# A change to a kernel

A Trainium2 kernel in raw Bass. Each change is traced through the code before it is run; then its result is given, and at the end why.

## The inputs

From the reference program:

~~~python
kernel_name = 'mk_gnn_preln_d1_gnn_r32_d9c630'
~~~

The reference program's inputs, by name, type and shape:

~~~text
x: float32 [500, 256]
src: int32 [16500]
dst: int32 [16500]
edge_attr_128: float32 [16500, 128]
edge_weight: float32 [16500]
L0_gnn_w1: float32 [256, 64]
L0_gnn_b1: float32 [64]
L0_gnn_kw1: float32 [128, 32]
L0_gnn_kb1: float32 [32]
L0_gnn_kw2: float32 [32, 4160]
L0_gnn_kb2: float32 [4160]
L0_gnn_w2: float32 [64, 256]
L0_gnn_b2: float32 [256]
L0_gnn_g_in: float32 [256]
L0_gnn_be_in: float32 [256]
L0_gnn_m_in: float32 [256]
L0_gnn_v_in: float32 [256]
L0_gnn_g_msg: float32 [64]
L0_gnn_be_msg: float32 [64]
L0_gnn_m_msg: float32 [64]
L0_gnn_v_msg: float32 [64]
L0_gnn_g_upd: float32 [64]
L0_gnn_be_upd: float32 [64]
L0_gnn_m_upd: float32 [64]
L0_gnn_v_upd: float32 [64]
L0_gnn_g_out: float32 [256]
L0_gnn_be_out: float32 [256]
L0_gnn_m_out: float32 [256]
L0_gnn_v_out: float32 [256]
~~~

## The kernel

This version passes the check below. Parts that the changes do not touch are left out, as marked.

~~~python
import concourse.bass as bass
from concourse import mybir
from contextlib import ExitStack
N, D, E, H, KH, DE = 500, 256, 16500, 64, 32, 128
P = 128
TILES = -(-E // P)
QT = 4
HT = QT // 2
GQ = 4
GT = QT * GQ
GROUPS = TILES // GT
assert TILES == GROUPS * GT + 1
FQUADS = GROUPS * GQ
QUADS = FQUADS + 1
PAIRS = 2 * FQUADS + 1
HALVES = 4
WIN = 2 * HALVES
C1 = KH + 1
RW = HALVES * C1
TW = RW + WIN
ODD_B, MAIN, EVEN_B = 0, 2, C1 + 2
CA = EVEN_B + 2
AW = N // 2 + HALVES - 1
NC, NP = 4, N // 4
SETTLED = 5
UPD_PART = 3
UPDATES = 6
SWEEPS = -(-N // WIN)
LEAD = 3
SPEC = 2
BEFORE = LEAD + 1
EDGE_STEPS = BEFORE + GROUPS - LEAD
SLOTS = LEAD + 1
FULL_NP = 112
AM_SPLIT = CA // 2
K_EVEN, K_ODD, K_BLOCKS = C1, C1 + 1, C1 + 2
K_PARTS = (0, 9, 18, 27, K_BLOCKS)
UPD_STEPS = 1 + (C1 + 1) // 2
WARM_FRONT = 28
K_LOADS = 16 * (len(K_PARTS) - 1)
YQ_BEFORE = LEAD * GQ + 1
SRC_PARTS = (GQ, GQ, 2 * GQ, 2 * GQ, 2 * GQ)
SRC_BEHIND = (LEAD, LEAD + 2, LEAD + 3)
assert sum(SRC_PARTS) == FQUADS
BN_EPS = LN_EPS = 1e-5
MID = (WIN - 1) / 2
SETS = 6
IN, MSG, UPD, OUT = slice(0, 2), 2, 3, slice(4, 6)
COLS = 5 * SETS + 1
PARAMS = 2 * H + KH + COLS + TILES + P + NC + H
def gnn_kernel(nc, x, src_row, src_first, src_dst, params, ea_t, kmat, w2t, out):
    fp32, bf16, i16, i32, u32 = (mybir.dt.float32, mybir.dt.bfloat16, mybir.dt.int16, mybir.dt.int32,
                                 mybir.dt.uint32)
    ALU = mybir.AluOpType
    ACT = mybir.ActivationFunctionType
    AX = mybir.AxisListType
    ds = bass.ds
    table_t = nc.dram_tensor("m_table", (2 * N + 1, H), fp32)
    halves = table_t.ap()
    table = halves.rearrange("r (k one) -> (r k) one", one=1)
    with ExitStack() as ctx:
        def sb(name, shape, dt=fp32):
            return ctx.enter_context(nc.sbuf_tensor(name, shape, dt))
        def pb(name, shape, dt=fp32):
            return ctx.enter_context(nc.psum_tensor(name, shape, dt))
        def sem(name):
            return ctx.enter_context(nc.semaphore(name))
        xs = sb("xs", [NP, 2, 2, D])
        srcx = sb("srcx", [P, SPEC * HT * P], i16)
        srcb = sb("srcb", [P, FQUADS * HT * P], i16)
        ends = sb("ends", [P, 3, TILES], i32)
        srce, dste, tile_i = ends[:, 0, :], ends[:, 1, :], ends[:, 2, :]
        ea = sb("ea", [P, LEAD + 1, GT * P])
        ea_last = sb("ea_last", [P, P])
        prm = sb("prm", [P, PARAMS])
        last = PARAMS - H
        w1s, kw1s, colp, we, ident, pcols, pair_sum = (prm[:, a:b] for a, b in (
            (0, 2 * H),
            (2 * H, 2 * H + KH),
            (2 * H + KH, 2 * H + KH + COLS),
            (last - P - NC - TILES, last - P - NC),
            (last - P - NC, last - NC),
# ... lines 83 to 90 left out
        nt = sb("nt", [P, SETS])
        scl = sb("scl", [P, SETS])
        bia = sb("bia", [P, SETS])
        w2e = sb("w2e", [P, D])
        shift = sb("shift", [P, D])
        diag = sb("diag", [P, 2, 2, P])
        ones_wide = sb("ones_wide", [P, P])
        yr = sb("yr", [P, 2, QT * P])
        zero = sb("zero", [P, 1])
        st = sb("st", [NP, NC, 6])
# ... lines 101 to 118 left out
        base = sb("base", [P, TILES])
        half_f = sb("half_f", [1, TILES - 1 + GT])
        half_i = sb("half_i", [1, TILES - 1 + GT], i32)
        rel = sb("rel", [P, TILES])
        step_i = sb("step_i", [P, TILES], i32)
# ... lines 124 to 126 left out
        worst = sb("worst", [P, 1])
        bad = sb("bad", [P, 1])
        back_in = sb("back_in", [P, TILES - SETTLED * GT])
        late = sb("late", [P, 1])
        ones = sb("ones", [P, 1])
        root_of_one = sb("root_of_one", [P, 1])
        flag = sb("flag", [1, 1], i32)
# ... lines 134 to 147 left out
        pf = pb("pf", [P, 2, 512])
        pr = pb("pr", [P, 2, 512])
        pa = pb("pa", [P, 4, 512])
        ld = {k: sem("ld_" + k) for k in ("x", "first", "src0", "src1", "src2", "src3", "src4", "ends", "k", "w2", "prm",
                                          "ea_last")}
# ... lines 153 to 185 left out
        y_rectified = sem("y_rectified")
        y_turned = sem("y_turned")
        edge_taken = sem("edge_taken")
# ... lines 189 to 202 left out
        diag_ready = sem("diag_ready")
# ... lines 204 to 209 left out
        block = ctx.enter_context(nc.Block())
        def y_bank(number):
            return pa[:, 2, :] if number == 1 else pr[:, 0, :]
        def out_bank(rows):
            return pf[0:NP, 1 - rows, rows * D:(rows + 1) * D] if rows < 2 else pa[0:NP, rows, 0:D]
        def load_flag(eng):
            eng.wait_ge(flag_ready, 1)
            return eng.value_load(flag[0:1, 0:1], min_val=0, max_val=P)
# ... lines 218 to 237 left out
        def _(sp):
            sp.dma_start(xs[full], x_rows[full]).then_inc(ld["x"], 16)
            sp.dma_start(prm[:], params).then_inc(ld["prm"], 16)
            half = GT * P // 2
            def load_src(part):
                cols = slice(sum(SRC_PARTS[:part]) * HT * P, sum(SRC_PARTS[:part + 1]) * HT * P)
                sp.dma_start(srcb[:, cols], src_row[:, cols].to_broadcast([P, SRC_PARTS[part] * HT * P])
                             ).then_inc(ld[f"src{part}"], 16)
            for i in range(2 * LEAD):
                if i == 2:
                    sp.dma_start(srcx[:], src_first.to_broadcast([P, SPEC * HT * P])).then_inc(ld["first"], 16)
                    load_src(0)
                sp.dma_start(ea[:, i // 2, i % 2 * half:(i % 2 + 1) * half],
                             ea_t[:, i * half:(i + 1) * half]).then_inc(ea_pre[i], 16)
            sp.dma_start(ea_last[:], ea_t[:, (TILES - 1) * P:]).then_inc(ld["ea_last"], 16)
            sp.dma_start(w2t_s[:].rearrange("p a k -> p (a k)"), w2t).then_inc(ld["w2"], 16)
            load_src(1)
            sp.wait_ge(zeros_ready, 1)
            sp.dma_start(halves[2 * N:2 * N + 1], mtab[0:1, 0, 0:H]).then_inc(end_sent, 16)
            sp.wait_ge(table_sent, 32)
            sp.dma_start(ea[:, LEAD, :], ea_t[:, LEAD * GT * P:(LEAD + 1) * GT * P]).then_inc(ea_in[0], 16)
            load_src(2)
            for g in range(LEAD + 1, GROUPS):
                sp.wait_ge(y_made, YQ_BEFORE + (g - LEAD) * GQ)
                sp.dma_start(ea[:, g % SLOTS, :], ea_t[:, g * GT * P:(g + 1) * GT * P]).then_inc(ea_in[g - LEAD], 16)
                blocks = slice(K_PARTS[g - SLOTS], K_PARTS[g - SLOTS + 1])
                sp.dma_start(kbd[:, blocks, :], kmat[:, blocks, :]).then_inc(ld["k"], 16)
                if g in SRC_BEHIND:
                    load_src(2 + SRC_BEHIND.index(g))
# ... lines 267 to 271 left out
        def _(pool):
            nc.gpsimd.memset(am[:, 0:AM_SPLIT, :], 0.0).then_inc(cleared, 1)
            def step(ins):
                done[0] += 1
                ins.then_inc(index_step, 1)
                pool.wait_ge(index_step, done[0])
            done = [0]
            pool.wait_ge(ld["ends"], 16)
            pool.wait_ge(odd_ready, 1)
            step(nc.gpsimd.tensor_tensor(base_i[:], tile_i, tpar_i, ALU.subtract))
# ... lines 282 to 289 left out
            nc.gpsimd.tensor_scalar(half_f[:, 0:SETTLED * GT], base[0:1, 0:SETTLED * GT], 0.5, None, ALU.mult)
            step(nc.gpsimd.tensor_scalar(half_f[:, SETTLED * GT:TILES], base[0:1, SETTLED * GT:], 0.5, float(NP),
                                         ALU.mult, ALU.max))
            nc.gpsimd.tensor_copy(half_i[:], half_f[:]).then_inc(ids_ready, 1)
            pool.wait_ge(ids_ready, 1)
            def sweep(s):
                p0 = s * PAIRS
                first_sweep = isinstance(s, int)
                if first_sweep:
                    pool.wait_ge(end_sent, 16)
                    pool.wait_ge(table_sent, 32)
                for qi in range(SPEC if first_sweep else 0, QUADS):
                    slot, t0 = qi % GQ, qi * QT
                    if qi >= GQ:
# ... lines 304 to 306 left out
                    if not first_sweep:
                        pool.sem_inc(gather_may_start, 1)
                    for t in range(HT if qi < FQUADS else 1):
                        pool.indirect_dma_start(
                            out=sg[:, slot, t, :], out_offset=None, in_=table,
# ... lines 312 to 317 left out
        def _(act):
            act.dma_start(xs[rest], x_rows[rest]).then_inc(ld["x"], 16)
            act.dma_start(ends[:], src_dst).then_inc(ld["ends"], 16)
            act.wait_ge(ones_ready, 1)
            nc.scalar.activation(root_of_one[:], ones[:], ACT.Sqrt)
            nc.scalar.copy(am[:, AM_SPLIT:, :], zero[:].unsqueeze(2).to_broadcast([P, CA - AM_SPLIT, AW])
                           ).then_inc(cleared, 1)
            def rectify(number, quads, buf, bank, parts=P, width=QT * P):
                act.wait_ge(y_made, quads)
                nc.scalar.activation(buf[0:parts, 0:width], bank[0:parts, 0:width], ACT.Relu,
                                     bias=kb1c[0:parts]).then_inc(y_rectified, 1)
            def store_r(t0, number, tiles=GT):
                act.wait_ge(y_turned, number + 1)
                if tiles == GT:
                    nc.scalar.copy(rsb[:, ds(t0, GT), :].rearrange("p (j i) c -> p i j c", i=QT),
                                   pr[:, 1, :].rearrange("p (i j c) -> p i j c", i=QT, j=GQ)).then_inc(edge_taken, 1)
                else:
                    nc.scalar.copy(rsb[:, t0, :], pr[:, 1, 0:KH]).then_inc(edge_taken, 1)
            act.wait_ge(stats_ready, 1)
            nc.scalar.activation(lsd[:], lv[:], ACT.Sqrt).then_inc(roots_ready, 1)
            act.wait_ge(stats_ready, 2)
            nc.scalar.activation(sd[:], var[:], ACT.Sqrt).then_inc(roots_ready, 1)
            act.wait_ge(ld["prm"], 16)
            def node_numbers(pair):
                at = slice(2 * pair, 2 * pair + 2)
                nc.scalar.copy(nid[:, at, :], pcols[:, at].unsqueeze(2).to_broadcast([P, 2, HT * P])).then_inc(nid_ready, 1)
            node_numbers(0)
            act.wait_ge(scales_ready, 1)
            for c in range(NC - 1):
                nc.scalar.activation(h[:, c, :], xs[:, c // 2, c % 2, :], ACT.Relu, scale=lrs[:, c:c + 1],
                                     bias=lnb[:, c:c + 1]).then_inc(h_ready, 1)
            node_numbers(1)
            act.wait_ge(scales_ready, 2)
            act.wait_ge(hT_ready, 1)
            for a in range(2):
                nc.scalar.activation(lit[:, a, :], pf[:, a, 0:N], ACT.Relu, scale=scl[:, a:a + 1],
                                     bias=bia[:, a:a + 1]).then_inc(li_ready, 1)
            act.wait_ge(z_ready, 1)
            nc.scalar.activation(mt[:], pa[:, 0, 0:N // 2], ACT.Relu, scale=scl[:, MSG:MSG + 1],
                                 bias=bia[:, MSG:MSG + 1]).then_inc(mt_ready, 1)
            rectify(0, GQ, yr[:, 0], y_bank(0))
            act.wait_ge(mT_again, 1)
            mp = pa[0:NP, 3, 0:NC * H].rearrange("p (c k) -> p c k", k=H)
            nc.scalar.copy(mtab[:, :, H:P], mp).then_inc(mtab_ready, 1)
            act.wait_ge(mtab_ready, 1)
            for part in (full, rest):
                act.dma_start(table_rows[part], mtab_rows[part]).then_inc(table_sent, 16)
            rectify(1, 2 * GQ, yr[:, 1], y_bank(1))
            store_r(0, 0)
            def sweep(s):
                f0, p0, t0 = s * FQUADS, s * PAIRS, s * TILES
                first_sweep = isinstance(s, int)
                def take_r(tile, qi, slot, tiles=QT, first=False):
                    if not first:
                        act.wait_ge(back_done, p0 + 2 * (qi - 3))
                    nc.scalar.copy(rq[:, slot, 0:tiles, 0:KH], rsb[:, ds(tile, tiles), :]).then_inc(r_ready, 1)
                def place_messages(qi, tile, pq, first=False):
                    act.wait_ge(front_done, f0 + (qi + 1))
                    if not first:
                        act.wait_ge(back_done, p0 + 2 * (qi - 1))
                    if first_sweep and isinstance(qi, int) and qi < SPEC:
                        for t in range(HT):
                            for b in range(2):
                                nc.scalar.activation(sg[:, qi, t, b * H:(b + 1) * H], pf[:, pq, (HT + t) * H:(HT + t + 1) * H],
                                                     ACT.Copy, scale=par[:, qi * QT + t:qi * QT + t + 1, b])
                    for t in range(HT):
                        for b in range(2):
                            ins = nc.scalar.activation(sm[:, pq, t, b, :], pf[:, pq, t * H:(t + 1) * H], ACT.Copy,
                                                       scale=par[:, ds(tile + t, 1), b])
                    ins.then_inc(sm_ready, 1)
                    if first_sweep and isinstance(qi, int) and qi == SPEC:
                        nc.scalar.copy(w2e[:], pf[:, pq, D:2 * D]).then_inc(w2e_ready, 1)
                    if first_sweep and isinstance(qi, int) and qi == SPEC + 1:
                        nc.scalar.copy(shift[:], pf[:, pq, D:2 * D]).then_inc(shift_ready, 1)
                    if first_sweep and isinstance(qi, int) and qi == SPEC + 2:
                        nc.scalar.copy(flag[:], pf[0:1, pq, D - 1:D]).then_inc(flag_ready, 1)
                def group(g, first=False, last=False, edge=False, early=False):
                    act.wait_ge(edge_taken, 2 if early else g - 1 + BEFORE if edge else EDGE_STEPS)
                    for q in range(GQ):
                        qi, tile = g * GQ + q, g * GT + q * QT
                        if not (last and q == GQ - 1):
                            place_messages(qi + 1, tile + QT + HT, (q + 1) % 2, first and q == 0)
                        if not (last and q == GQ - 1):
                            take_r(tile + 2 * QT, qi + 2, (q + 2) % GQ, 1 if last and q == GQ - 2 else QT,
                                   first and q < 2)
                        if early and q == 0:
                            rectify(LEAD, YQ_BEFORE, yr[:, 1], y_bank(LEAD), KH, P)
                            store_r((LEAD - 1) * GT, LEAD - 1)
                        if early and q == 1:
                            store_r(TILES - 1, LEAD, 1)
                        if edge and q == 2:
                            act.wait_ge(y_turned, g - 1 + BEFORE)
                            rectify(g - 1 + BEFORE, g * GQ + YQ_BEFORE, yr[:, 1], y_bank(0))
                        if edge and q == GQ - 1:
                            store_r(g * GT + (LEAD - 1) * GT, g - 1 + BEFORE)
                act.wait_ge(edge_taken, 1 if first_sweep else EDGE_STEPS)
                for q in range(2):
                    take_r(q * QT, q, q, first=True)
                place_messages(0, HT, 0, first=True)
                if first_sweep:
                    for a in range(2):
                        for j, v in enumerate((scl, bia)):
                            ins = nc.scalar.activation(diag[:, j, a, :], ident, ACT.Copy, scale=v[:, 4 + a:5 + a])
                    ins.then_inc(diag_ready, 1)
                    rectify(2, 3 * GQ, yr[:, 0], y_bank(2))
                    store_r(GT, 1)
                group(0, first=True, early=first_sweep)
                if first_sweep:
                    with act.Fori(1, GROUPS - LEAD + 1) as g:
                        group(g, edge=True)
                    with act.Fori(GROUPS - LEAD + 1, GROUPS - 1) as g:
                        group(g)
                else:
                    with act.Fori(1, GROUPS - 1) as g:
                        group(g)
                group(GROUPS - 1, last=True)
            act.wait_ge(ids_ready, 1)
            sweep(0)
            missed = load_flag(act)
            def ending():
                for c in range(2):
                    act.wait_ge(u_done, c + 1)
                    nc.scalar.copy(usum[:, c], pr[:, :, c * P:c * P + NP]).then_inc(halves_copied, 1)
                    act.wait_ge(halves_summed, c + 1)
                    nc.scalar.activation(updt[:, c * NP:(c + 1) * NP], pf[:, c, 0:NP], ACT.Relu,
                                         scale=scl[:, UPD:UPD + 1], bias=bia[:, UPD:UPD + 1]).then_inc(updt_ready, 1)
                for c in range(2):
                    act.wait_ge(out_ready, 2 * c + 2)
                    act.dma_start(out_rows_of[rest, c], outs[rest, c]).then_inc(out_sent, 16)
            finish(act, missed, sweep, ending)
        @block.vector
        def _(dve):
            done = [0]
            def step(ins):
                done[0] += 1
                ins.then_inc(dv, 1)
                dve.wait_ge(dv, done[0])
            def inverse_root(r, s, v, t):
                step(nc.vector.reciprocal(r, s))
                step(nc.vector.scalar_tensor_tensor(out=t, in0=r, scalar=-0.5, in1=r, op0=ALU.mult, op1=ALU.mult))
                step(nc.vector.tensor_tensor(t, t, v, ALU.mult))
                step(nc.vector.scalar_tensor_tensor(out=r, in0=t, scalar=1.5, in1=r, op0=ALU.add, op1=ALU.mult))
            nc.vector.memset(idle[:], 0.0).then_inc(idle_ready, 1)
            nc.vector.memset(zero[:], 0.0)
            nc.vector.memset(ones[:], 1.0).then_inc(ones_ready, 1)
            nc.vector.memset(ones_wide[:], 1.0)
            nc.vector.memset(mtab[:], 0.0).then_inc(zeros_ready, 1)
            nc.vector.memset(half_f[:], 0.0)
            step(nc.vector.memset(rq[:], 0.0))
            nc.vector.memset(rq[:, :, :, KH:C1], 1.0)
            dve.wait_ge(ld["x"], 32)
            for c in range(NC):
                ins = nc.vector.bn_stats(st[:, c, :], xs[:, c // 2, c % 2, :])
# ... lines 471 to 474 left out
            nc.vector.tensor_scalar_add(lv[:], mv[:, :, 1], LN_EPS).then_inc(stats_ready, 1)
            dve.wait_ge(ld["prm"], 16)
            nc.vector.tensor_scalar_add(var[:], colp[:, 3 * SETS:4 * SETS], BN_EPS).then_inc(stats_ready, 1)
            dve.wait_ge(ld["ends"], 16)
            nc.vector.tensor_single_scalar(odd[:], ends[:, 1:3, :], 1, op=ALU.bitwise_and).then_inc(odd_ready, 1)
            dve.wait_ge(roots_ready, 1)
# ... lines 481 to 490 left out
            inverse_root(rs[:], sd[:], var[:], nt[:])
            step(nc.vector.tensor_tensor(scl[:], colp[:, 0:SETS], rs[:], ALU.mult))
            step(nc.vector.tensor_tensor(nt[:], colp[:, 2 * SETS:3 * SETS], colp[:, 4 * SETS:5 * SETS], ALU.subtract))
            step(nc.vector.tensor_tensor(nt[:], nt[:], scl[:], ALU.mult))
            nc.vector.tensor_tensor(bia[:], colp[:, SETS:2 * SETS], nt[:], ALU.subtract).then_inc(scales_ready, 1)
            def slot_weights():
                for a in range(HALVES):
                    for b in range(2):
                        ins = nc.vector.scalar_tensor_tensor(out=wsel[:, :, b, a], in0=rel[:],
                                                             scalar=float(2 * a + b), in1=we[:],
                                                             op0=ALU.is_equal, op1=ALU.mult)
                return ins
            def half_weights():
                return nc.vector.tensor_tensor(wa[:], wsel[:, :, 0, :], wsel[:, :, 1, :], ALU.add)
            def make_m3():
                dve.wait_ge(mT_ready, 1)
                mp = pa[0:NP, 1, 0:NC * H].rearrange("p (c k) -> p c k", k=H)
                nc.vector.tensor_copy(m3[:, :, 0, :], mp).then_inc(m3_ready, 1)
                dve.wait_ge(m3_ready, 1)
                step(nc.vector.tensor_tensor(mrem[:], mp, m3[:, :, 0, :], ALU.subtract))
                nc.vector.tensor_copy(m3[:, :, 1, :], mrem[:]).then_inc(m3_ready, 1)
                dve.wait_ge(m3_ready, 2)
                step(nc.vector.tensor_tensor(mrem2[:], mrem[:], m3[:, :, 1, :], ALU.subtract))
                nc.vector.tensor_copy(m3[:, :, 2, :], mrem2[:]).then_inc(m3_ready, 1)
            def mark_far():
                step(nc.vector.tensor_scalar_add(off[:], rel[:], -MID))
                step(nc.vector.tensor_tensor(off[:], off[:], off[:], ALU.mult))
                step(nc.vector.reduce_max(worst[:], off[:], AX.X))
            def mark_misses():
                nc.vector.tensor_scalar(back_in[:], base[:, SETTLED * GT:], float(2 * NP), None, ALU.is_lt)
                step(nc.vector.tensor_scalar(bad[:], worst[:], MID * MID + 0.5, None, ALU.is_gt))
                step(nc.vector.reduce_max(late[:], back_in[:], AX.X))
                nc.vector.tensor_tensor(bad[:], bad[:], late[:], ALU.max).then_inc(bad_ready, 1)
            regs = [dve.alloc_register(f"half{t}") for t in range(GT + 1)]
            def sweep(s):
                f0, q0, p0, a0 = s * FQUADS, s * QUADS, s * PAIRS, s * TILES
                first_sweep = isinstance(s, int)
                def one_hot(qi, slot, chunks=range(NC), first=False):
                    if chunks[0] == 0 and not first:
                        dve.wait_ge(front_done, f0 + (qi - 3))
                    n, at = len(chunks), slice(chunks[0], chunks[-1] + 1)
                    ins = nc.vector.tensor_tensor(
                        oh[:, slot, at, :],
                        srcb[0:NP, ds(qi * (HT * P), HT * P)].unsqueeze(1).to_broadcast([NP, n, HT * P]),
                        nid[0:NP, at, :], ALU.is_equal)
                    if chunks[-1] == NC - 1:
                        ins.then_inc(onehot_ready, 1)
                def outer(t0, qi, q, h, tiles=HT, first=False):
                    if h == 0:
                        dve.wait_ge(r_ready, q0 + (qi + 1))
                    if not first:
                        dve.wait_ge(back_done, p0 + 2 * (qi - 2) + (h + 1))
                    at = slice(h * HT, h * HT + tiles)
                    nc.vector.tensor_tensor(
                        rhs[:, q % 2, at], rq[:, q % GQ, at, 0:C1].unsqueeze(3).to_broadcast([P, tiles, C1, HALVES]),
                        wa[:, ds(t0 + h * HT, tiles), :].unsqueeze(2).to_broadcast([P, tiles, C1, HALVES]),
                        ALU.mult).then_inc(rhs_ready, 1)
                def load_places(t0):
                    dve.reg_load(regs[:], half_i[0:1, ds(t0, GT + 1)])
                def places(first, tiles=QT):
                    return [dve.snap(r, min_val=0, max_val=AW - HALVES) for r in regs[first:first + tiles]]
                def add(place, qi, q, t, first=False):
                    if t % HT == 0:
                        dve.wait_ge(back_done, p0 + 2 * qi + (t // HT + 1))
                    if not (first and t == 0 and first_sweep):
                        dve.wait_ge(added, a0 + QT * qi + t)
                    blocks = slice(ODD_B, EVEN_B) if t % 2 else slice(MAIN, CA)
                    win = am[:, blocks, ds(place, HALVES)]
                    got = pa[:, 2 * (q % 2) + t // HT, t % HT * TW:(t % HT + 1) * TW]
                    nc.vector.tensor_tensor(win, win, got.rearrange("p (c a) -> p c a", a=HALVES),
                                            ALU.add).then_inc(added, 1)
                def group(g, first=False, last=False):
                    for q in range(GQ):
                        qi, t0 = g * GQ + q, g * GT + q * QT
                        outers = 2 if not last or q < GQ - 2 else 1 if q == GQ - 2 else 0
                        at = places(q * QT)
                        if q == GQ - 1 and not last:
                            load_places(g * GT + GT)
                        for t in range(QT):
                            add(at[t], qi, q, t, first and q == 0)
                            if t % HT == 0 and t // HT < outers:
                                outer(t0 + 2 * QT, qi + 2, q + 2, t // HT, HT if outers == 2 else 1)
                            if t % HT == 1 and not last:
                                one_hot(qi + GQ, q, range(t - 1, t + 1))
                        if first and first_sweep and q == 0:
                            mark_far()
                        if first and first_sweep and q == 1:
                            mark_misses()
                def extra_one_hot(q):
                    nc.vector.tensor_tensor(
                        ohx[:, q], srcx[0:NP, q * HT * P:(q + 1) * HT * P].unsqueeze(1).to_broadcast([NP, NC, HT * P]),
                        nid[0:NP], ALU.is_equal).then_inc(extra_ready, 1)
                def add_shift(c):
                    dve.wait_ge(shift_ready, 1)
                    nc.vector.tensor_tensor(xs[:, c], xs[:, c], shift[0:NP].unsqueeze(1).to_broadcast([NP, 2, D]), ALU.add
                                            ).then_inc(xb_ready, 1)
                def first_outers(q):
                    for h in range(2):
                        outer(q * QT, q, q, h, first=True)
                if first_sweep:
                    dve.wait_ge(places_ready, 1)
                    step(slot_weights())
                    dve.wait_ge(nid_ready, 2)
                    dve.wait_ge(ld["first"], 16)
                    dve.wait_ge(ld["src0"], 16)
                    one_hot(0, 0, first=True)
                    extra_one_hot(0)
                    make_m3()
                    step(half_weights())
                    one_hot(1, 1, first=True)
                    extra_one_hot(1)
                    for q in range(2):
                        first_outers(q)
                    one_hot(2, 2, first=True)
                    dve.wait_ge(ids_ready, 1)
                    load_places(0)
                    one_hot(3, 3, first=True)
                    dve.wait_ge(ld["src1"], 16)
                    dve.wait_ge(cleared, 2)
                else:
                    for q in range(GQ):
                        one_hot(q, q, first=True)
                    for q in range(2):
                        first_outers(q)
                    load_places(0)
                group(0, first=True)
                if first_sweep:
                    add_shift(0)
                for part in range(2, len(SRC_PARTS)):
                    if first_sweep:
                        dve.wait_ge(ld[f"src{part}"], 16)
                    with dve.Fori(2 * part - 3, 2 * part - 1) as g:
                        group(g)
                    if first_sweep and part == 2:
                        add_shift(1)
                group(GROUPS - 1, last=True)
                add(places(GT, 1)[0], FQUADS, GQ, 0)
                dve.wait_ge(added, a0 + TILES)
            sweep(0)
            dve.sem_inc(sweep_done, 1)
            missed = load_flag(dve)
            def ending():
                dve.wait_ge(xb_ready, 2)
                for c in range(NC):
                    dve.wait_ge(out_mm, c + 1)
                    nc.vector.tensor_tensor(outs[:, c // 2, c % 2, :], xs[:, c // 2, c % 2, :],
                                            out_bank(c), ALU.add).then_inc(out_ready, 1)
# ... lines 638 to 660 left out
            dve.end_ifs()
        @block.tensor
        def _(pe):
            def edge_quad(j, ea_quad, bank, width=QT * P):
                nc.tensor.matmul(bank[j * KH:(j + 1) * KH, 0:width], kw1s, ea_quad, start=True, stop=True,
                                 tile_position=(0, j * KH)).then_inc(y_made, 1)
            def turn(number, buf, parts=P, tiles=QT):
                pe.wait_ge(y_rectified, number + 1)
                if not isinstance(number, int) or number > 0:
                    pe.wait_ge(edge_taken, number)
                for i in range(tiles):
                    ins = nc.tensor.transpose(pr[:, 1, i * P:i * P + parts], buf[0:parts, i * P:(i + 1) * P],
                                              ident[0:parts, 0:parts])
                ins.then_inc(y_turned, 1)
            def early_quads(g, quads):
                for j in quads:
                    if j % 2 == 0:
                        pe.wait_ge(ea_pre[2 * g + j // 2], 16)
                    edge_quad(j, ea[:, g, j * QT * P:(j + 1) * QT * P], y_bank(g))
            def keep_busy(times, bank):
                for i in range(times):
                    nc.tensor.matmul(bank, idle[:, 0:P], idle[:], start=True, stop=True)
            pe.wait_ge(idle_ready, 1)
            keep_busy(WARM_FRONT, pa[:, 3, :])
            pe.wait_ge(ld["prm"], 16)
            for i, c in enumerate((0, 1, NC - 1, 2)):
                if c == NC - 1:
                    pe.wait_ge(h_last_ready, 1)
                else:
                    pe.wait_ge(h_ready, c + 1)
                at = (c % 2 * 2 + c // 2) * NP
                for a in range(2):
                    ins = nc.tensor.transpose(pf[:, a, at:at + NP], h[:, c, a * P:(a + 1) * P],
                                              ident[0:NP, 0:NP])
            ins.then_inc(hT_ready, 1)
            for a in range(2):
                pe.wait_ge(li_ready, a + 1)
                for b in range(2):
                    ins = nc.tensor.matmul(pa[b * H:(b + 1) * H, 0, 0:N // 2], w1s[:, a * H:(a + 1) * H],
                                           lit[:, a, b * (N // 2):(b + 1) * (N // 2)], start=a == 0, stop=a == 1,
                                           tile_position=(0, b * H))
            ins.then_inc(z_ready, 1)
            early_quads(0, range(GQ))
            def turn_m(bank):
                for i in range(2):
                    ins = nc.tensor.transpose(bank[0:NP, i * P:(i + 1) * P], mt[:, i * NP:(i + 1) * NP], ident)
                return ins
            pe.wait_ge(mt_ready, 1)
            turn_m(pa[:, 1, :]).then_inc(mT_ready, 1)
            turn_m(pa[:, 3, :]).then_inc(mT_again, 1)
            early_quads(1, range(GQ))
            turn(0, yr[:, 0])
            def out_layer_scale():
                pe.wait_ge(diag_ready, 1)
                pe.wait_ge(ld["w2"], 16)
                for a in range(2):
                    nc.tensor.matmul(pf[:, SPEC % 2, D + a * P:D + (a + 1) * P], w2t_s[:, a, :], diag[:, 0, a, :],
                                     start=True, stop=True)
            def out_layer_shift():
                for a in range(2):
                    nc.tensor.matmul(pf[:, (SPEC + 1) % 2, D + a * P:D + (a + 1) * P], ones_wide[:], diag[:, 1, a, :],
                                     start=True, stop=True)
            def count_misses():
                pe.wait_ge(bad_ready, 1)
                nc.tensor.matmul(pf[0:1, SPEC % 2, D - 1:D], bad[:], ones[:], start=True, stop=True)
            def update(half, steps):
                nodes = slice(half * NP, (half + 1) * NP)
                into = slice(half * P, half * P + NP)
                for i in steps:
                    if i == 0:
                        for b in range(2):
                            for j, (k0, at) in enumerate(((K_EVEN, EVEN_B), (K_ODD, ODD_B))):
                                ins = nc.tensor.matmul(pr[j * H:(j + 1) * H, b, into], kbd[:, k0, :], am[:, at + b, nodes],
                                                       start=True, stop=False, tile_position=(0, j * H))
                    else:
                        for j in range(2):
                            c = 2 * (i - 1) + j
                            if c < C1:
                                for b in range(2):
                                    rows = slice(b * H, (b + 1) * H)
                                    ins = nc.tensor.matmul(pr[j * H:(j + 1) * H, b, into], kbd[rows, c, :],
                                                           am[rows, MAIN + c, nodes], start=False, stop=c >= C1 - 2,
                                                           tile_position=(b * H, j * H))
                return ins
            def sweep(s):
                f0, q0, p0 = s * FQUADS, s * QUADS, s * PAIRS
                first_sweep = isinstance(s, int)
                def front(qi, slot, first=False):
                    pe.wait_ge(onehot_ready, f0 + (qi + 1))
                    if not first:
                        pe.wait_ge(sm_ready, f0 + (qi - 1))
                    pq = slot % 2
                    spec = first_sweep and isinstance(qi, int) and qi < SPEC
                    if spec:
                        pe.wait_ge(extra_ready, qi + 1)
                    if first_sweep and isinstance(qi, int) and qi == SPEC + 2:
                        pe.wait_ge(w2e_ready, 1)
                        count_misses()
                    if first_sweep and isinstance(qi, int) and qi == SPEC + 3:
                        pe.wait_ge(shift_ready, 1)
                    if first_sweep and isinstance(qi, int) and qi == SPEC + 4:
                        pe.wait_ge(flag_ready, 1)
                    if first_sweep and isinstance(qi, int) and qi == SPEC:
                        out_layer_scale()
                    if first_sweep and isinstance(qi, int) and qi == SPEC + 1:
                        out_layer_shift()
                    for part in range(3):
                        if first_sweep and first:
                            pe.wait_ge(m3_ready, part + 1)
                    for t in range(QT if spec else HT):
                        made = oh[:, slot] if t < HT else ohx[:, qi]
                        for c in range(NC):
                            for part in range(3):
                                ins = nc.tensor.matmul(pf[:, pq, t * H:(t + 1) * H],
                                                       made[:, c, t % HT * P:(t % HT + 1) * P], m3[:, c, part, :],
                                                       start=c == 0 and part == 0, stop=c == NC - 1 and part == 2)
                    ins.then_inc(front_done, 1)
                def back(g, qi, q, tiles=QT, first=False):
                    pq, slot = q % 2, q % GQ
                    for h in range(-(-tiles // HT)):
                        n = min(tiles, HT)
                        if h == 0:
                            visits = (g + 1) * (16 * HT) if tiles == QT else GROUPS * 16 * HT + 16
                            visits -= 16 * HT if slot < SPEC else 0
                            if first_sweep and qi < SPEC:
                                pe.wait_ge(sm_ready, qi + 1)
                            else:
                                pe.wait_ge(gathered[slot], s * (GROUPS * 16 * HT + 16 * (slot == 0)) + visits)
                            pe.wait_ge(r_ready, q0 + (qi + 1))
                        else:
                            pe.wait_ge(sm_ready, f0 + (qi + 1))
                        pe.wait_ge(rhs_ready, p0 + 2 * qi + (h + 1))
                        if not first:
                            pe.wait_ge(added, s * TILES + QT * (qi - 2) + (h + 1) * HT)
                        bank = pa[:, 2 * pq + h, :]
                        for i in range(n):
                            messages = sg[:, slot, i, :] if h == 0 else sm[:, pq, i].rearrange("p b k -> p (b k)")
                            at = i * (RW + 2 * WIN)
                            nc.tensor.matmul(bank[:, at:at + RW], messages,
                                             rhs[:, pq, h * HT + i].rearrange("p c a -> p (c a)"),
                                             start=True, stop=True)
                        nc.tensor.matmul(bank[:, RW:RW + n * WIN],
                                         rq[:, slot, h * HT:(h + 1) * HT, :].rearrange("p t c -> p (t c)"),
                                         wsel[:, ds(g * GT + (q * QT + h * HT), n), :, :]
                                         .rearrange("p t b a -> p (t b a)"),
                                         start=True, stop=True).then_inc(back_done, 1)
                def group(g, first=False, last=False, edge=False, updates=False, early=False):
                    for q in range(GQ):
                        qi = g * GQ + q
                        if not (last and q == GQ - 1):
                            front(qi + 1, (q + 1) % GQ, first=first and q == 0)
                        if early and q == 0:
                            pe.wait_ge(y_rectified, LEAD)
                            pe.wait_ge(ld["ea_last"], 16)
                            edge_quad(0, ea_last[:], y_bank(LEAD), P)
                            turn(LEAD - 1, yr[:, (LEAD - 1) % 2])
                        if early and q == 1:
                            turn(LEAD, yr[:, 1], KH, 1)
                        if edge and q == 1:
                            pe.wait_ge(y_rectified, g - 1 + BEFORE)
                            pe.wait_ge(ea_in[g - 1], 16)
                            for j in range(GQ):
                                edge_quad(j, ea[:, (g - 1 + LEAD) % SLOTS, j * QT * P:(j + 1) * QT * P], y_bank(0))
                        if edge and q == GQ - 1:
                            turn(g - 1 + BEFORE, yr[:, 1])
                        back(g, qi, q, first=first and q < 2)
                        part = (g - SETTLED - 1) * GQ + q if updates else -1
                        part = -1 if part >= UPDATES else part
                        if part == 0:
                            pe.wait_ge(added, SETTLED * GT)
                            pe.wait_ge(edge_taken, EDGE_STEPS)
                            pe.wait_ge(ld["k"], K_LOADS)
                        if part >= 0:
                            ins = update(0, range(part * UPD_PART, (part + 1) * UPD_PART))
                            if part == UPDATES - 1:
                                ins.then_inc(first_half_made, 1)
                if first_sweep:
                    pe.wait_ge(y_rectified, 1)
                    early_quads(2, range(GQ))
                front(0, 0, first=True)
                if first_sweep:
                    turn(1, yr[:, 1])
                group(0, first=True, early=first_sweep)
                if first_sweep:
                    for g in range(1, SETTLED):
                        group(g, edge=True)
                    for g in range(SETTLED, GROUPS):
                        group(g, last=g == GROUPS - 1, edge=g <= GROUPS - LEAD, updates=True)
                else:
                    with pe.Fori(1, GROUPS - 1) as g:
                        group(g)
                    group(GROUPS - 1, last=True)
                back(GROUPS - 1, FQUADS, GQ, 1)
            def redo_first_half():
                update(0, range(UPD_STEPS)).then_inc(first_half_made, 1)
                pe.wait_ge(first_half_made, 2)
            def out_rows(c):
                pe.wait_ge(updt_ready, c + 1)
                for b in range(2):
                    nc.tensor.matmul(out_bank(2 * c + b), updt[b * H:(b + 1) * H, c * NP:(c + 1) * NP],
                                     w2e[b * H:(b + 1) * H, :], start=True, stop=True).then_inc(out_mm, 1)
            def sum_halves(c):
                pe.wait_ge(halves_copied, c + 1)
                if c:
                    pe.wait_ge(out_ready, 2)
                for b in range(2):
                    ins = nc.tensor.matmul(pf[b * H:(b + 1) * H, c, 0:NP], pair_sum, usum[:, c, b, :],
                                           start=True, stop=True, tile_position=(0, b * H))
                ins.then_inc(halves_summed, 1)
            def ending():
                pe.wait_ge(first_half_made, 1)
                pe.sem_inc(u_done, 1)
                sum_halves(0)
                out_rows(0)
                pe.wait_ge(sweep_done, 1)
                update(1, range(UPD_STEPS)).then_inc(u_done, 1)
                sum_halves(1)
                out_rows(1)
# ... lines 879 to 881 left out
def kernel(x, src, dst, edge_attr_128, edge_weight, **params):
# ... lines 883 to 899 left out
    cols += [none, none, twice(p["b1"]), none, p["b2"][:P], p["b2"][P:], np.tile(p["kb1"], GQ)]
# ... lines 901 to 906 left out
    arrays = {
        "x": np.asarray(x),
        "src_row": low(src)[:FQUADS * QT * P].reshape(FQUADS, 2, HT * P)[:, 1].reshape(1, -1),
        "src_first": low(src)[:SPEC * QT * P].reshape(SPEC, 2, HT * P)[:, 0].reshape(1, -1),
        "src_dst": np.stack([src.reshape(TILES, P).T, dst.reshape(TILES, P).T,
                             np.broadcast_to(dst[None, ::P], (P, TILES))], axis=1),
        "params": np.concatenate([p["w1"].reshape(2, P, H).transpose(1, 0, 2).reshape(P, 2 * H), p["kw1"],
# ... lines 914 to 916 left out
                                  np.tile(np.eye(H, dtype=np.float32), (2, 1))], axis=1),
# ... lines 918 to 922 left out
    args = [nc.dram_tensor(k, v.shape, mb.dt.from_np(v.dtype), kind="ExternalInput").ap() for k, v in arrays.items()]
    args.append(nc.dram_tensor("out_x", (N, D), mb.dt.float32, kind="ExternalOutput").ap())
# ... lines 925 to 928 left out
~~~

## The check

Each version is built for the chip and then run in the instruction-level simulator with its race detector on. The run must end, and the outputs must be finite and agree with the reference within bounds. A version can fail by a data race, a semaphore race, a deadlock, NaN or inf, wrong values, a read of memory that it has not written, or a refusal by the build. The simulator fills memory that was never written with NaN and refuses most reads of bytes that still belong to an earlier tile.

## Change 1, to the kernel above

~~~diff
--- before.py
+++ after.py
@@ -27,7 +27,7 @@
 UPDATES = 6
 SWEEPS = -(-N // WIN)
 LEAD = 3
-SPEC = 2
+SPEC = 3
 BEFORE = LEAD + 1
 EDGE_STEPS = BEFORE + GROUPS - LEAD
 SLOTS = LEAD + 1
@@ -389,10 +389,9 @@
                         nc.scalar.copy(w2e[:], pf[:, pq, D:2 * D]).then_inc(w2e_ready, 1)
                     if first_sweep and isinstance(qi, int) and qi == SPEC + 1:
                         nc.scalar.copy(shift[:], pf[:, pq, D:2 * D]).then_inc(shift_ready, 1)
-                    if first_sweep and isinstance(qi, int) and qi == SPEC + 2:
                         nc.scalar.copy(flag[:], pf[0:1, pq, D - 1:D]).then_inc(flag_ready, 1)
                 def group(g, first=False, last=False, edge=False, early=False):
-                    act.wait_ge(edge_taken, 2 if early else g - 1 + BEFORE if edge else EDGE_STEPS)
+                    act.wait_ge(edge_taken, 1 if early else g - 1 + BEFORE if edge else EDGE_STEPS)
                     for q in range(GQ):
                         qi, tile = g * GQ + q, g * GT + q * QT
                         if not (last and q == GQ - 1):
@@ -401,9 +400,16 @@
                             take_r(tile + 2 * QT, qi + 2, (q + 2) % GQ, 1 if last and q == GQ - 2 else QT,
                                    first and q < 2)
                         if early and q == 0:
+                            rectify(2, 3 * GQ, yr[:, 0], y_bank(2))
+                            store_r(GT, 1)
+                            for a in range(2):
+                                for j, v in enumerate((scl, bia)):
+                                    ins = nc.scalar.activation(diag[:, j, a, :], ident, ACT.Copy, scale=v[:, 4 + a:5 + a])
+                            ins.then_inc(diag_ready, 1)
                             rectify(LEAD, YQ_BEFORE, yr[:, 1], y_bank(LEAD), KH, P)
                             store_r((LEAD - 1) * GT, LEAD - 1)
                         if early and q == 1:
+                            act.wait_ge(edge_taken, 2)
                             store_r(TILES - 1, LEAD, 1)
                         if edge and q == 2:
                             act.wait_ge(y_turned, g - 1 + BEFORE)
@@ -414,13 +420,6 @@
                 for q in range(2):
                     take_r(q * QT, q, q, first=True)
                 place_messages(0, HT, 0, first=True)
-                if first_sweep:
-                    for a in range(2):
-                        for j, v in enumerate((scl, bia)):
-                            ins = nc.scalar.activation(diag[:, j, a, :], ident, ACT.Copy, scale=v[:, 4 + a:5 + a])
-                    ins.then_inc(diag_ready, 1)
-                    rectify(2, 3 * GQ, yr[:, 0], y_bank(2))
-                    store_r(GT, 1)
                 group(0, first=True, early=first_sweep)
                 if first_sweep:
                     with act.Fori(1, GROUPS - LEAD + 1) as g:
@@ -602,6 +601,7 @@
                     for q in range(2):
                         first_outers(q)
                     one_hot(2, 2, first=True)
+                    extra_one_hot(2)
                     dve.wait_ge(ids_ready, 1)
                     load_places(0)
                     one_hot(3, 3, first=True)
@@ -722,7 +722,7 @@
                                      start=True, stop=True)
             def count_misses():
                 pe.wait_ge(bad_ready, 1)
-                nc.tensor.matmul(pf[0:1, SPEC % 2, D - 1:D], bad[:], ones[:], start=True, stop=True)
+                nc.tensor.matmul(pf[0:1, (SPEC + 1) % 2, D - 1:D], bad[:], ones[:], start=True, stop=True)
             def update(half, steps):
                 nodes = slice(half * NP, (half + 1) * NP)
                 into = slice(half * P, half * P + NP)
@@ -755,15 +755,14 @@
                         pe.wait_ge(extra_ready, qi + 1)
                     if first_sweep and isinstance(qi, int) and qi == SPEC + 2:
                         pe.wait_ge(w2e_ready, 1)
-                        count_misses()
                     if first_sweep and isinstance(qi, int) and qi == SPEC + 3:
                         pe.wait_ge(shift_ready, 1)
-                    if first_sweep and isinstance(qi, int) and qi == SPEC + 4:
                         pe.wait_ge(flag_ready, 1)
                     if first_sweep and isinstance(qi, int) and qi == SPEC:
                         out_layer_scale()
                     if first_sweep and isinstance(qi, int) and qi == SPEC + 1:
                         out_layer_shift()
+                        count_misses()
                     for part in range(3):
                         if first_sweep and first:
                             pe.wait_ge(m3_ready, part + 1)
@@ -809,13 +808,6 @@
                         qi = g * GQ + q
                         if not (last and q == GQ - 1):
                             front(qi + 1, (q + 1) % GQ, first=first and q == 0)
-                        if early and q == 0:
-                            pe.wait_ge(y_rectified, LEAD)
-                            pe.wait_ge(ld["ea_last"], 16)
-                            edge_quad(0, ea_last[:], y_bank(LEAD), P)
-                            turn(LEAD - 1, yr[:, (LEAD - 1) % 2])
-                        if early and q == 1:
-                            turn(LEAD, yr[:, 1], KH, 1)
                         if edge and q == 1:
                             pe.wait_ge(y_rectified, g - 1 + BEFORE)
                             pe.wait_ge(ea_in[g - 1], 16)
@@ -824,6 +816,13 @@
                         if edge and q == GQ - 1:
                             turn(g - 1 + BEFORE, yr[:, 1])
                         back(g, qi, q, first=first and q < 2)
+                        if early and q == 0:
+                            pe.wait_ge(y_rectified, LEAD)
+                            pe.wait_ge(ld["ea_last"], 16)
+                            edge_quad(0, ea_last[:], y_bank(LEAD), P)
+                            turn(LEAD - 1, yr[:, (LEAD - 1) % 2])
+                        if early and q == 1:
+                            turn(LEAD, yr[:, 1], KH, 1)
                         part = (g - SETTLED - 1) * GQ + q if updates else -1
                         part = -1 if part >= UPDATES else part
                         if part == 0:
~~~

### Trace

1. The hunks in order.
 - `SPEC` 2 to 3: sizes `srcx`, `src_first`, the Pool loop start, the `gathered` counts and the `pf` bank parities.
 - `place_messages`: the `flag` copy joins the `shift` copy at `SPEC + 1`.
 - ACT `group`: the early wait on `edge_taken` goes from 2 to 1. `rectify(2)`, `store_r(GT, 1)` and the `diag` block enter q 0, and a wait for 2 enters q 1. The old block before `group(0)` goes.
 - DVE: `extra_one_hot(2)`.
 - PE: `count_misses` uses bank `(SPEC + 1) % 2` and runs in front(4). The `flag_ready` wait joins front(6). The last edge quad, turn(2) and turn(3) move behind `back`.

2. Constants: TILES = 129, GT = 16, GROUPS = 8, FQUADS = 32. `srcx` holds 3*256 columns. The host slices `low(src)[:1536].reshape(3, 2, 256)[:, 0]`, giving 768 values, which matches the DMA width. `srcx` grows by 512 bytes per partition. The declaration of `ohx` is left out, so its extent for index 2 is not guessed at.

3. Does quad 2 have all of its speculative operands? DVE issues `one_hot(2, 2)` and then `extra_one_hot(2)`, reading `srcx[:, 512:768]` after `ld["first"]` and `nid` after `nid_ready` 2. Its increment takes `extra_ready` to 3. front(2) waits for `extra_ready` 3 and `onehot_ready` 3, then writes `pf` bank 0, columns 0 to 255.

4. Can front(2) collide with ACT reading bank 0 for quad 0? front(2) waits for `sm_ready` 1. That increment sits on the last activation of `place_messages(0)`, behind the speculative ones. ACT is a strict FIFO queue per the Trainium skill's PSUM page, and all those reads precede the signalling instruction. front(4) likewise waits for `sm_ready` 3, the last activation of quad 2. Banks are free at both writes.

5. Who supplies `sg[:, 2]`? `place_messages(2)` is called in `group(0)` at q = 1 with the integer 2, so it takes the speculative branch and writes both halves of t = 0 and 1. `back` with qi = 2 waits for `sm_ready` 3. Pool starts at qi = 3. For slot 2 in group 1, `visits` = 2*32 - 32 = 32, equal to the two gathers of quad 6. In group 7 it is 224, seven rounds. A second sweep adds 256 and asks 256 + 32 - 32 = 256 at group 0; the semaphore holds 224 and reaches 256 after its first round. Slot 3 keeps 32 at group 0, and quad 3 is gathered. The Pool reuse wait for qi >= GQ is left out; slot 2 is now in the position slots 0 and 1 had.

6. The output-layer pieces by quad.
 - front(3): `out_layer_scale` writes bank 1, columns 256 to 511, after `diag_ready`. `place_messages(3)` has pq 1 and copies `w2e`. front(5) waits for `w2e_ready` before reusing bank 1.
 - front(4): `out_layer_shift` writes bank 0, columns 256 to 511. `count_misses` writes bank 0, column 255. The quad's messages take columns 0 to 127. These are separate columns, and each start/stop group is closed before the next, so clearing bits over the bank loses no partial sum.
 - `place_messages(4)` is in static `group(0)` at q = 3, so the integer test holds. It copies `shift` and `flag` from bank 0 after `front_done` 5. front(6) waits for both.

 Column 255 was last written by front(2)'s t = 3, whose reader is covered by `sm_ready` 3. Every later write to bank 0 is covered.

7. Does `bad_ready` in front(4) close a loop? `mark_misses` is in DVE q 1. It needs `back_done` 4, `r_ready` 4 and `front_done` 2. PE has finished back(1) and back(2) before front(4), or can issue them with two adds done. ACT `take_r(3)` is behind `place_messages(2)`, which needs `front_done` 3. The loop is open. `add_shift(0)` follows DVE `group(0)` and needs `place_messages(4)`, which needs `back_done` 6 and `front_done` 5; neither needs the shift addition.

8. The edge chain by hand. PE: early_quads(2) brings `y_made` to 12 and fills `pr` bank 0 after `y_rectified` 1. front(0) follows, then turn(1) after `y_rectified` 2 and `edge_taken` 1. Then front(1) and back(0), which needs `sm_ready` 1, `r_ready` 1 and `rhs_ready` 2, all produced ahead of ACT's moved block. PE then waits for `y_rectified` 3.
 ACT q 0: `place_messages(1)` needs front(1); `take_r(8)` has no back wait. `rectify(2)` finds `y_made` 12 and raises `y_rectified` to 3. `store_r(16, 1)` finds `y_turned` 2 and gives `edge_taken` 2. `diag` follows. `rectify(3)` needs `y_made` 13, which PE makes without `diag`. turn(2) needs `edge_taken` 2, already supplied. `store_r(32, 2)` then gives 3.
 PE q 1: front(2), back(1) with `sm_ready` 2, and turn(3) with `y_rectified` 4 and `edge_taken` 3. ACT q 1 needs `front_done` 3 and `back_done` 2, then `y_turned` 4. No circular wait appears.

9. Are buffers overwritten early? `edge_quad` on the last edge tile writes `pr` bank 0 after `rectify(2)` has read it. `rectify(3)` overwrites `yr[:, 1]` after `store_r(16, 1)` saw `y_turned` 2, so turn(1) has read it. turn(2) and turn(3) overwrite `pr` bank 1 only after `edge_taken` 2 and 3. back(0) and back(1) write `pa`, not `pr`.

10. Does weakening the group wait expose `rsb`? q 0 reads tiles 8 to 11 and q 1 reads 12 to 15, all from `store_r(0, 0)` under `edge_taken` 1. q 2 reads 16 to 19, written by the moved store in q 0. The added `act.wait_ge(edge_taken, 2)` in q 1 stands between, so the same-engine read after write is fenced. Group 1 waits for 4 before reading tiles from 32 on.

11. Is `diag` late? front(3) runs at PE q 2, behind turn(3), which itself needs `store_r(32, 2)`; that comes after `diag` on ACT. `scl` and `bia` were awaited through `scales_ready` 2. The operand kinds are unchanged.

12. No fault was found in the printed lines. The riskiest new access is `take_r(16)` on tiles stored one quad earlier, closed by `act.wait_ge(edge_taken, 2)`; next is front(2) filling column 255, closed for front(4) by `sm_ready` 3. Residual doubt rests on the unprinted `ohx` size and Pool waits. The forecast is a pass.

Verdict before the run: it passes the check (chance of passing: 88 in 100).

### Result

The version passed the check. It also gave the right result on a Trainium2 chip.

## Why change 1 passed

A near version deadlocked:

~~~text
DeadlockException: Deadlock detected!
simulate(): machine quiescent with 5 timeline(s) still parked — deadlock:
  Core 0: ACT waits for an instruction of its own.
  The program has branches, so an instruction said to be still to come may never run.
  Core 0: ACT is stuck at I-716 (EventSemaphore, just before kernel.py:381): edge_taken (Sem159) is 1 and must be >= 2. ACT I-729 (TensorCopy, kernel.py:332) would add 1, but comes 11 instructions after this wait, on the same engine; 3 more instructions would add to it.
[cut]
~~~

From that version to this one:

~~~diff
--- before.py
+++ after.py
@@ -392,5 +392,5 @@
                         nc.scalar.copy(flag[:], pf[0:1, pq, D - 1:D]).then_inc(flag_ready, 1)
                 def group(g, first=False, last=False, edge=False, early=False):
-                    act.wait_ge(edge_taken, 2 if early else g - 1 + BEFORE if edge else EDGE_STEPS)
+                    act.wait_ge(edge_taken, 1 if early else g - 1 + BEFORE if edge else EDGE_STEPS)
                     for q in range(GQ):
                         qi, tile = g * GQ + q, g * GT + q * QT
@@ -410,4 +410,5 @@
                             store_r((LEAD - 1) * GT, LEAD - 1)
                         if early and q == 1:
+                            act.wait_ge(edge_taken, 2)
                             store_r(TILES - 1, LEAD, 1)
                         if edge and q == 2:
~~~

The weak place is the start of the early `group(0)`. Change 1 moves `store_r(GT, 1)` inside q 0, so when ACT reaches the group only `store_r(0, 0)` has run and `edge_taken` is 1. The line that keeps it right is `act.wait_ge(edge_taken, 1 if early else ...)`. The near version asked for 2 there. Its message shows ACT parked with `edge_taken` at 1, needing 2, and the next increment, I-729, 11 instructions later on ACT itself. That is likely the copy in `store_r(GT, 1)`.

Asking for 1 is enough: q 0 and q 1 read `rsb` tiles 8 to 15, all written by `store_r(0, 0)`. Tiles 16 to 19 are first read in q 2, behind the added `act.wait_ge(edge_taken, 2)`. By the code, the `y_turned` 4 wait in q 1 implies this as well, since `turn(LEAD, yr[:, 1], KH, 1)` first waits for `edge_taken` 3. No run shows the version without the added wait.

The deciding rule comes from the code and the message: an in-order engine must not wait for an increment that only its own later instruction makes.

The trace in hindsight. Steps 8 and 10 decided it: `edge_taken` runs 1, 2, 3, and tiles 16 to 19 are read in q 2 only.

Step 7 is false in "can issue them with two adds done". The second half of back(2) waits for `QT * (qi - 2) + (h + 1) * HT` = 4 adds. DVE makes those four in q 0, so the loop stays open.

Step 12 is false in "stored one quad earlier". `store_r(GT, 1)` runs in q 0 and `take_r(16)` in q 2, two quads apart, as step 10 has it; the wait in q 1 still lies between them.

Step 2 left the extent of `ohx` open, and step 5 left the Pool reuse wait open. The pass settles both for the checked run, and the correct chip result agrees. The second-sweep arithmetic in step 5 rests on code alone; whether the check entered that sweep is not shown.

To carry over. When increments of a semaphore are moved behind a wait on the same engine, recount the value at that wait and lower it only as far as the reads that follow allow. Then find the first read of the later-stored data and the wait in front of it.
